# A change to a kernel

A Trainium2 kernel in raw Bass. Each change is traced through the code before it is run; then its result is given, and at the end why.

## The kernel

This version passes the check below. Parts that the changes do not touch are left out, as marked.

~~~python
from contextlib import ExitStack
import numpy as np
import concourse.bass as bass
from concourse import mybir
F32 = mybir.dt.float32
F32R = mybir.dt.float32r
F16 = mybir.dt.float16
I32 = mybir.dt.int32
U32 = mybir.dt.uint32
U8 = mybir.dt.uint8
ALU = mybir.AluOpType
ACT = mybir.ActivationFunctionType
AX = mybir.AxisListType
P = 128
B, S, D = 8, 256, 512
T = B * S
NT = T // P
TPB = S // P
DC = D // P
NH, HD = 16, 32
HG = P // HD
E, K, I = 64, 8, 192
NBLK = T * K // P + E
# ... lines 24 to 28 left out
F, FC = 1408, 1408 // P
# ... lines 30 to 32 left out
class Steps:
    def __init__(self, nc, ctx, name, names, lag=4):
        self.sem, self.names, self.lag, self.at = ctx.enter_context(nc.semaphore(name)), names, lag, 0
    def start(self, eng):
        eng.sem_inc(self.sem, self.lag * len(self.names))
    def done(self, ins, name):
        assert self.names[self.at] == name, (self.names[self.at], name)
        self.at = (self.at + 1) % len(self.names)
        ins.then_inc(self.sem, 1)
    def value(self, unit, name):
        return (unit + self.lag) * len(self.names) + self.names.index(name) + 1
    def wait(self, eng, unit, name):
        eng.wait_ge(self.sem, self.value(unit, name))
# ... lines 46 to 48 left out
    def __init__(self, nc, ctx, name, eng=None):
        self.sem, self.n, self.eng = ctx.enter_context(nc.semaphore(name)), 0, eng
# ... lines 51 to 54 left out
def project(nc, x_in, ctxT_in, wT_in, rows_in, X, qT, kT, V, ident):
    with ExitStack() as ctx:
        sb = lambda name, shape, dt=F32: ctx.enter_context(nc.sbuf_tensor(name, shape, dt))
        ps = lambda name, shape, dt=F32: ctx.enter_context(nc.psum_tensor(name, shape, dt))
        sem = lambda name: ctx.enter_context(nc.semaphore(name))
        W = sb("proj_w", [P, 3, DC, D])
        rows = sb("proj_rows", [P, 5, D])
# ... lines 62 to 69 left out
        pxT, pk, pq, pv, pkT, pqT = [ps(n, [P, D]) for n in ("pxT", "pk", "pq", "pv", "pkT", "pqT")]
# ... lines 71 to 75 left out
        pe = Steps(nc, ctx, "p_pe", ["xT", "k", "q", "v", "kT", "qT"])
        dve = Steps(nc, ctx, "p_dve", ["xT", "kb", "qb", "kr", "kn", "qr", "qn", "vb"])
        act = Steps(nc, ctx, "p_act", ["ksq", "ksd", "qsq", "qsd", "kT", "qT"])
        pool = Steps(nc, ctx, "p_pool", ["xc", "lnc", "xn"])
        block = ctx.enter_context(nc.Block())
        @block.sync
        def _(eng):
            for n in range(4):
                eng.dma_start(X[:, 4 * n:4 * n + 4, :],
                              x_in.rearrange("(n t p) d -> n p t d", p=P, t=4)[n]).then_inc(s_x[n], 16)
            eng.dma_start(W[:, 1, :, :], wT_in[1]).then_inc(s_w[1], 16)
            with eng.Fori(0, NT // 2) as i:
                for par in range(2):
                    t = i * 2 + par
                    pe.wait(eng, t - 2, "v")
                    eng.dma_start(ctxT[:, par, :, :], ctxT_in[t, :, :, :]).then_inc(s_c[par], 16)
        @block.scalar
        def _(eng):
            act.start(eng)
            eng.dma_start(W[:, 0, :, :], wT_in[0]).then_inc(s_w[0], 16)
            eng.dma_start(rows[:, :, :], rows_in[0:5, :].unsqueeze(0).to_broadcast([P, 5, D])).then_inc(s_rows, 16)
# ... lines 97 to 100 left out
            with eng.Fori(0, NT) as t:
                for x, psum, sbuf in (("k", kb, kms), ("q", qb, qms)):
# ... lines 103 to 106 left out
                    act.done(eng.activation(sq[:, :], psum[:, :], ACT.Square, accum_out=sbuf[:, 0:1]), x + "sq")
                    act.wait(eng, t, x + "sq")
                    act.done(eng.activation(sbuf[:, 1:2], sbuf[:, 0:1], ACT.Sqrt, bias=eps[:, 0:1], scale=1.0 / D), x + "sd")
                for x, psum, dst in (("k", pkT, kT), ("q", pqT, qT)):
                    pe.wait(eng, t, x + "T")
                    act.done(eng.activation(dst[:, :, bass.ts(t, P)], psum[:, :].rearrange("p (c n) -> p c n", c=DC),
                                            ACT.Copy), x + "T")
        @block.gpsimd
        def _(eng):
            pool.start(eng)
            eng.memset(ident[:, :], 0.0).then_inc(s_id, 1)
            eng.wait_ge(s_id, 1)
            eng.affine_select(out=ident[:, :], in_=ident[:, :], compare_op=ALU.not_equal, fill=1.0, base=0,
                              pattern=[[-1, P]], channel_multiplier=1).then_inc(s_id, 1)
            eng.wait_ge(s_ln, 1)
            with eng.Fori(0, NT // 2) as i:
                for par in range(2):
                    t = i * 2 + par
                    pool.wait(eng, t - 1, "xn")
                    pool.done(eng.tensor_copy(xc[:, :], X[:, t, :]), "xc")
# ... lines 127 to 130 left out
                    pool.done(eng.tensor_scalar(xn[:, par, :], xc[:, :], lnc[:, 0:1], lnc[:, 1:2], ALU.mult, ALU.add), "xn")
        @block.tensor
        def _(eng):
            pe.start(eng)
            eng.wait_ge(s_id, 2)
            for s in s_w:
                eng.wait_ge(s, 16)
            with eng.Fori(0, NT // 2) as i:
                for par in range(2):
                    t = i * 2 + par
                    pool.wait(eng, t, "xn")
                    dve.wait(eng, t - 1, "xT")
                    for c in range(DC):
                        m = eng.transpose(pxT[:, bass.ts(c, P)], xn[:, par, bass.ts(c, P)], ident[:, :])
                    pe.done(m, "xT")
                    eng.wait_ge(s_c[par], 16 * (i + 1))
                    for x, psum, lhs, w, free in (("k", pk, ctxT, 1, "kb"), ("q", pq, xnT, 0, "qb"), ("v", pv, ctxT, 2, "vb")):
                        if x == "q":
                            dve.wait(eng, t, "xT")
                        dve.wait(eng, t - 1, free)
                        for c in range(DC):
                            m = eng.matmul(psum[:, :], lhs[:, par, c, :], W[:, w, c, :], start=c == 0, stop=c == DC - 1)
                        pe.done(m, x)
                    for x, psum, src in (("k", pkT, kn), ("q", pqT, qn)):
                        dve.wait(eng, t, x + "n")
                        act.wait(eng, t - 1, x + "T")
                        for c in range(DC):
                            m = eng.transpose(psum[:, bass.ts(c, P)], src[:, bass.ts(c, P)], ident[:, :])
                        pe.done(m, x + "T")
        @block.vector
        def _(eng):
            dve.start(eng)
            link = Chain(nc, ctx, "p_link", eng)
            for t in range(NT):
                if t % 4 == 0:
                    eng.wait_ge(s_x[t // 4], 16)
                    apart(eng, s_apart)
                last = eng.bn_stats(stats[:, t, :], X[:, t, :])
            link(last)
            for t in range(NT):
                last = eng.bn_aggr(mv[:, t, :], stats[:, t, :])
            link(last)
            link(eng.tensor_scalar_add(mv[:, :, 1], mv[:, :, 1], LN_EPS))
            eng.sem_inc(s_mv, 1)
            eng.wait_ge(s_sd, 1)
            link(eng.reciprocal(rstd, rstd))
            eng.scalar_tensor_tensor(shift, mv[:, :, 0], -1.0, rstd, ALU.mult, ALU.mult).then_inc(s_ln, 1)
            eng.wait_ge(s_rows, 16)
            link(eng.tensor_scalar_mul(rows[:, 3, :], rows[:, 3, :], -HD ** -0.5))
            link(eng.memset(eps[:, :], RMS_EPS))
            eng.sem_inc(s_eps, 1)
            with eng.Fori(0, NT // 2) as i:
                for par in range(2):
                    t = i * 2 + par
                    pe.wait(eng, t, "xT")
                    pe.wait(eng, t - 2, "q")
                    dve.done(eng.tensor_copy(xnT[:, par, :, :], pxT[:, :].rearrange("p (c n) -> p c n", c=DC)), "xT")
                    for x, psum, dst, bias in (("k", pk, kb, 2), ("q", pq, qb, 0)):
                        pe.wait(eng, t, x)
                        act.wait(eng, t - 1, x + "sq")
                        dve.done(eng.tensor_tensor(dst[:, :], psum[:, :], rows[:, bias, :], ALU.add), x + "b")
                    for x, src, root, inv, dst, w in (("k", kb, kms, krs, kn, 3), ("q", qb, qms, qrs, qn, 1)):
                        act.wait(eng, t, x + "sd")
                        dve.done(eng.reciprocal(inv[:, :], root[:, 1:2]), x + "r")
                        dve.wait(eng, t, x + "r")
                        pe.wait(eng, t - 1, x + "T")
                        dve.done(eng.scalar_tensor_tensor(dst[:, :], src[:, :], inv[:, 0:1], rows[:, w, :],
                                                          ALU.mult, ALU.mult), x + "n")
# ... lines 199 to 221 stand in the diff
        @block.sync
        def _(eng):
            rest = y_dram.rearrange("(n p) d -> n p d", p=P)[T * K // P:NBLK]
            eng.wait_ge(s_zero, 1)
            for n in range(NBLK - T * K // P):
                eng.dma_start(rest[n], zero[:, :]).then_inc(s_rest, 16)
            half = DC * F
            eng.dma_start(ffn_gu[:, 0:half], a["ffn_gT"].rearrange("p c f -> p (c f)")).then_inc(s_words, 16)
            eng.dma_start(ffn_gu[:, half:2 * half], a["ffn_uT"].rearrange("p c f -> p (c f)")).then_inc(s_words, 16)
            eng.dma_start(ffn_d, a["ffn_dT"].rearrange("p f d -> p (f d)")).then_inc(s_words, 16)
# ... lines 232 to 241 stand in the diff
                actT.wait(eng, u, "T3")
        @block.tensor
        def _(eng):
# ... lines 245 to 338 stand in the diff
        for u in range(unroll):
            one(i * unroll + u, u, lambda k: True)
    for t in range(n - peel, n):
        one(t, t % unroll, lambda k, t=t: t + k < n)
def route(nc, a, h_dram, X, qT, L, mask, m8, ident):
    with ExitStack() as ctx:
        sb = lambda name, shape, dt=F32: ctx.enter_context(nc.sbuf_tensor(name, shape, dt))
        ps = lambda name, shape, dt=F32: ctx.enter_context(nc.psum_tensor(name, shape, dt))
        sem = lambda name: ctx.enter_context(nc.semaphore(name))
        Wo, ob, Wr = sb("wo", [P, DC, D]), sb("ob", [P, D]), sb("router_w", [P, DC, E])
        oT, add, h, hT = sb("oT", [P, 2, DC, P]), sb("add", [P, D]), sb("h", [P, 2, D]), sb("hT", [P, 2, DC, P])
        stats, mv, lnp = sb("ln2_stats", [P, NT, 6]), sb("ln2_mv", [P, NT, 2]), sb("ln2_scale_shift", [P, NT, 2])
        logit, rest, top = sb("logit", [P, E]), sb("rest", [P, E]), sb("top", [P, K])
        po, ph, pl = [ps(f"po{i}", [P, D]) for i in range(2)], [ps(f"ph{i}", [P, D]) for i in range(2)], [ps(f"pl{i}", [P, E]) for i in range(2)]
        s_w, s_ob, s_r, s_h = sem("r_w"), sem("r_ob"), sem("r_r"), [sem(f"r_h{i}") for i in range(2)]
        s_apart, s_var, s_root, s_ln = sem("r_apart"), sem("r_var"), sem("r_root"), sem("r_ln")
        pool = Steps(nc, ctx, "r_pool", ["oT"])
        peO, peH, peL = Steps(nc, ctx, "r_peO", ["o"]), Steps(nc, ctx, "r_peH", ["hT"]), Steps(nc, ctx, "r_peL", ["l"])
        dveA = Steps(nc, ctx, "r_dveA", ["add", "x", "stats"])
        dveH = Steps(nc, ctx, "r_dveH", ["hT"])
        dveB = Steps(nc, ctx, "r_dveB", ["l", "top", "rest", "mask", "L", "m8"])
        act = Steps(nc, ctx, "r_act", ["h"])
        block = ctx.enter_context(nc.Block())
        @block.sync
        def _(eng):
            eng.dma_start(Wo[:, :, :], a["attn_wT"][3]).then_inc(s_w, 16)
            eng.dma_start(ob[:, :], a["rows"][5:6, :].to_broadcast([P, D])).then_inc(s_ob, 16)
            eng.dma_start(Wr[:, :, :], a["router_wT"]).then_inc(s_r, 16)
            def one(t, u, later):
                act.wait(eng, t, "h")
                eng.dma_start(h_dram[bass.ts(t, P), :], h[:, u, :]).then_inc(s_h[u], 16)
            by_unit(eng, one, NT, 2, 0)
            for s in s_h:
                eng.wait_ge(s, 16 * NT // 2)
        @block.gpsimd
        def _(eng):
            pool.start(eng)
            def one(t, u, later):
                peO.wait(eng, t - 2, "o")
                pool.done(eng.tensor_copy(oT[:, u, :, :], qT[:, :, bass.ts(t, P)]), "oT")
            by_unit(eng, one, NT, 2, 0)
        @block.tensor
        def _(eng):
            for x in (peO, peH, peL):
                x.start(eng)
            eng.wait_ge(s_w, 16)
            def project_out(t, u, later):
                pool.wait(eng, t, "oT")
                dveA.wait(eng, t - 2, "add")
                for c in range(DC):
                    m = eng.matmul(po[u][:, :], oT[:, u, c, :], Wo[:, c, :], start=c == 0, stop=c == DC - 1)
                peO.done(m, "o")
            by_unit(eng, project_out, NT, 2, 0)
            def turn(t, u):
                act.wait(eng, t, "h")
                dveH.wait(eng, t - 2, "hT")
                for c in range(DC):
                    m = eng.transpose(ph[u][:, bass.ts(c, P)], h[:, u, bass.ts(c, P)], ident[:, :])
                peH.done(m, "hT")
            turn(0, 0)
            eng.wait_ge(s_r, 16)
            def one(t, u, later):
                if later(1):
                    turn(t + 1, 1 - u)
# ... lines 403 to 409 left out
        def _(eng):
# ... lines 411 to 414 left out
            def norm(t, u):
                peH.wait(eng, t - 2, "hT")
                act.done(eng.activation(h[:, u, :], X[:, t, :], ACT.Identity, bias=lnp[:, t, 1:2], scale=lnp[:, t, 0:1]), "h")
# ... lines 418 to 424 left out
        def _(eng):
# ... lines 426 to 429 left out
            def residual(t, u, later):
                peO.wait(eng, t, "o")
                dveA.done(eng.tensor_tensor(add[:, :], po[u][:, :], ob[:, :], ALU.add), "add")
                dveA.wait(eng, t, "add")
                dveA.done(eng.tensor_tensor(X[:, t, :], X[:, t, :], add[:, :], ALU.add), "x")
                dveA.wait(eng, t, "x")
                apart(eng, s_apart)
                dveA.done(eng.bn_stats(stats[:, t, :], X[:, t, :]), "stats")
# ... lines 438 to 444 left out
            def turned(t, u):
                peH.wait(eng, t, "hT")
                peL.wait(eng, t - 2, "l")
                dveH.done(eng.tensor_copy(hT[:, u, :, :], ph[u][:, :].rearrange("p (c n) -> p c n", c=DC)), "hT")
            turned(0, 0)
            def one(t, u, later):
                if later(1):
                    turned(t + 1, 1 - u)
# ... lines 453 to 466 left out
def place(nc, a, W, Wgu, ffn_gu, s_ffn, L, mask, m8, slot8, w8, blk_tok, endb, blk_tab, tab_dram):
    with ExitStack() as ctx:
        sb = lambda name, shape, dt=F32: ctx.enter_context(nc.sbuf_tensor(name, shape, dt))
        ps = lambda name, shape, dt=F32: ctx.enter_context(nc.psum_tensor(name, shape, dt))
        sem = lambda name: ctx.enter_context(nc.semaphore(name))
        mask16, before, ones16 = sb("mask16", [P, NT * E], F16), sb("before", [P, P], F16), sb("ones16", [P, P], F16)
        total, inv = sb("total", [P, NT]), sb("winv", [P, NT])
        pre = sb("pre", [P, NT + 1, E])
        cnt_i, nblk, one_e, first, end = sb("cnt_i", [P, E], I32), sb("nblk", [P, E]), sb("one_e", [P, E]), sb("first", [P, E]), sb("end", [P, E])
        key, key8, hit = sb("key", [P, NT, E]), sb("key8", [P, NT, K]), sb("hit", [P, NT, E])
# ... lines 477 to 483 left out
        le = sb("le", [P, E])
        prank, pcnt = [ps(f"prank{i}", [P, 512]) for i in range(2)], [ps(f"pcnt{i}", [P, 512]) for i in range(2)]
        plist = ps("plist", [P, NTAB])
        s_exp, s_iota, s_rank, s_m16, s_tab, s_tab2, s_ls = sem("l_exp"), sem("l_iota"), sem("l_rank"), sem("l_m16"), sem("l_tab"), sem("l_tab2"), sem("l_ls")
        s_lsub, s_apart = sem("l_lsub"), sem("l_apart")
        dveP = Steps(nc, ctx, "l_dveP", ["pre"])
        dveH = Steps(nc, ctx, "l_dveH", [f"h{k}" for k in range(K)])
        peL = Steps(nc, ctx, "l_peL", [f"l{k}" for k in range(K)])
        dual = lambda t, banks: banks[t // 8][:, bass.ts(t % 8, E)]
        block = ctx.enter_context(nc.Block())
        @block.gpsimd
        def _(eng):
# ... lines 496 to 512 left out
        def _(eng):
# ... lines 514 to 516 left out
            for i in range(2):
                eng.matmul(prank[i][:, :], before[:, :], mask16[:, bass.ts(i, 512)], start=True, stop=True)
                m = eng.matmul(pcnt[i][:, :], ones16[:, :], mask16[:, bass.ts(i, 512)], start=True, stop=True)
# ... lines 520 to 530 left out
        def _(eng):
            eng.wait_ge(s_lsub, 1)
            eng.activation(L[:, :, :], L[:, :, :], ACT.Exp).then_inc(s_exp, 1)
# ... lines 534 to 537 left out
        def _(eng):
# ... lines 539 to 555 left out
        def _(eng):
# ... lines 557 to 561 left out
            link(eng.tensor_tensor(L[:, :, :], L[:, :, :], m8[:, :, 0:1].to_broadcast([P, NT, E]), ALU.subtract))
# ... lines 563 to 573 left out
            link(eng.tensor_tensor_scan(end[:, :], one_e[:, :], nblk[:, :], 0.0, ALU.mult, ALU.add))
            link(eng.tensor_copy(endb[:, :], end[:, :]))
            link(eng.tensor_tensor(first[:, :], end[:, :], nblk[:, :], ALU.subtract))
            link(eng.tensor_scalar_mul(first[:, :], first[:, :], float(P)))
            eng.wait_ge(s_iota, 1)
            for i in range(2):
                for prev in range(2):
                    link(eng.tensor_scalar(le[:, :], end[:, :], b_f[:, i, prev:prev + 1], None, ALU.is_le))
                    link(eng.reduce_sum(be[:, i, prev:prev + 1], le[:, :], axis=AX.X))
            link(eng.tensor_scalar_min(be[:, :, :], be[:, :, :], float(E - 1)))
            link(eng.tensor_copy(tab[:, :, 0], be[:, :, 0]))
            link(eng.tensor_tensor(new[:, :], be[:, :, 0], be[:, :, 1], ALU.subtract))
            link(eng.tensor_tensor(new[:, :], new[:, :], be[:, :, 0], ALU.mult))
            link(eng.tensor_scalar(be[:, :, 0], be[:, :, 0], float(E - NWB), None, ALU.is_le))
            link(eng.tensor_tensor(tab[:, :, 1], new[:, :], be[:, :, 0], ALU.mult))
            eng.sem_inc(s_tab, 1)
            for i in range(2):
                half = slice(i * 8, i * 8 + 8)
                link(eng.tensor_tensor(key[:, half, :], prank[i][:, :].rearrange("p (t e) -> p t e", e=E), pre[:, half, :], ALU.add))
            link(eng.tensor_tensor(key[:, :, :], key[:, :, :], first[:, :].unsqueeze(1).to_broadcast([P, NT, E]), ALU.add))
            link(eng.tensor_scalar(key[:, :, :], key[:, :, :], -1.0, SLOT_TOP, ALU.mult, ALU.add))
            link(eng.tensor_tensor(key[:, :, :], key[:, :, :], mask[:, :, :], ALU.mult))
# ... lines 596 to 598 left out
            link(eng.tensor_scalar(slot_f[:, :, :], key8[:, :, :], -1.0, SLOT_TOP, ALU.mult, ALU.add))
# ... lines 600 to 605 left out
            with eng.Fori(0, NT) as t:
                for k in range(K):
                    peL.wait(eng, t - 1, f"l{k}")
                    eng.tensor_scalar(hotr[:, k, :], it_row[:, :], row_f[:, t, k:k + 1], None, ALU.is_equal)
                    dveH.done(eng.tensor_scalar(hotb[:, k, :], it_blk[:, :], blk_f[:, t, k:k + 1], tok[:, bass.ds(t, 1)],
                                                ALU.is_equal, ALU.mult), f"h{k}")
# ... lines 612 to 614 left out
            link(eng.tensor_tensor(L[:, :, :], L[:, :, :], mask[:, :, :], ALU.mult))
            link(eng.reduce_sum(total[:, :], L[:, :, :], axis=AX.X))
            link(eng.reciprocal(inv[:, :], total[:, :]))
            link(eng.tensor_tensor(L[:, :, :], L[:, :, :], inv[:, :].unsqueeze(2).to_broadcast([P, NT, E]), ALU.mult))
            for k in range(K):
                link(eng.tensor_tensor(hit[:, :, :], key[:, :, :], key8[:, :, k:k + 1].to_broadcast([P, NT, E]), ALU.is_equal))
                link(eng.tensor_tensor(hit[:, :, :], hit[:, :, :], L[:, :, :], ALU.mult))
                link(eng.reduce_sum(w8[:, :, k], hit[:, :, :], axis=AX.X))
class ExpertWeights:
    def __init__(self, nc, ctx, a):
        sb = lambda name, shape, dt=F32: ctx.enter_context(nc.sbuf_tensor(name, shape, dt))
# ... lines 626 to 628 left out
        self.gu = [sb(f"wgu_{h}", [P, NWB * DC, 2 * I], F32R) for h in ("high", "low")]
        self.d = [sb(f"wd_{h}", [P, NWB * 2, D], F32R) for h in ("high", "low")]
# ... lines 631 to 639 left out
    def high_gu(self, eng, n, buf):
        eng.wait_ge(self.s_raw, n + 1)
        at = bass.ds(buf * DC, DC)
        eng.activation(self.gu[0][:, at, :], self.raw_gu[:, at, :], ACT.Copy).then_inc(self.s_high_gu, 1)
    def high_d(self, eng, n, buf):
        eng.wait_ge(self.s_raw, n + 1)
        at = bass.ds(buf * 2, 2)
        eng.activation(self.d[0][:, at, :], self.raw_d[:, at, :], ACT.Copy).then_inc(self.s_high_d, 1)
# ... lines 648 to 655 left out
    def raw_free(self, eng, n, s_apart):
        for low in (self.s_low_gu, self.s_low_d):
            eng.wait_ge(low, n + 1)
# ... lines 659 to 661 left out
def used_groups(eng, endb):
    end = eng.value_load(endb[0:1, E - 1:E], min_val=T * K // P, max_val=NBLK)
    return eng.snap((end + GB - 1) // GB, min_val=T * K // P // GB, max_val=NBLK // GB)
def norm_scales(nc, ctx, name, eng, link, mv, lnp, s_var, s_root):
# ... lines 666 to 668 left out
    link(eng.reciprocal(lnp[:, :, 0], lnp[:, :, 0]))
    link(eng.scalar_tensor_tensor(lnp[:, :, 1], mv[:, :, 0], -1.0, lnp[:, :, 0], ALU.mult, ALU.mult))
def experts(nc, h_dram, y_dram, W, Wgu, ffn_d, spares, low_bits, s_ffn, blk_tok, endb, blk_tab, ident):
    with ExitStack() as ctx:
        sb = lambda name, shape, dt=F32: ctx.enter_context(nc.sbuf_tensor(name, shape, dt))
        ps = lambda name, shape, dt=F32: ctx.enter_context(nc.psum_tensor(name, shape, dt))
# ... lines 675 to 680 left out
        px, pg, ph, py = [[ps(f"m_{n}{i}", [P, D]) for i in range(2)] for n in ("x", "g", "h", "y")]
# ... lines 682 to 685 left out
        s_words, dveD = [sem(f"m_words{r}") for r in range(len(rounds))], Steps(nc, ctx, "m_dveD", ["words"])
        peX, peG = Steps(nc, ctx, "m_peX", ["xT"]), Steps(nc, ctx, "m_peG", ["g"])
        peH, peY = Steps(nc, ctx, "m_peH", ["hT"]), Steps(nc, ctx, "m_peY", ["y"])
        dveX, dveH, dveT = Steps(nc, ctx, "m_dveX", ["xTl"]), Steps(nc, ctx, "m_dveH", ["h"]), Steps(nc, ctx, "m_dveT", ["hTc", "hTl"])
        actX, actS = Steps(nc, ctx, "m_actX", ["xTh"]), Steps(nc, ctx, "m_actS", ["silu"])
        actT, actY = Steps(nc, ctx, "m_actT", ["hTh"]), Steps(nc, ctx, "m_actY", ["y"])
        poolI = Steps(nc, ctx, "m_poolI", ["idx"])
        dveB = Steps(nc, ctx, "m_dveB", ["bits"])
        block = ctx.enter_context(nc.Block())
        THREE = ((0, 0), (0, 1), (1, 0))
        def entry(eng, b):
            e = eng.value_load(blk_tab[0:1, bass.ds((b + 2) * 2, 1)], min_val=0, max_val=E - 1)
            return e, eng.snap(e % NWB, min_val=0, max_val=NWB - 1)
        def begun(eng, b, most=E - NWB):
            return eng.value_load(blk_tab[0:1, bass.ds((b + 2) * 2 + 1, 1)], min_val=0, max_val=most)
        def split_next(eng, e, first, part):
            with eng.If(e > 0):
                n = e + (NWB - 1)
                peY.wait(eng, first - 1, "y")
                part(eng, n, n % NWB)
        @block.sync
        def _(eng):
            def one(b, u):
                e = begun(eng, b)
                actY.wait(eng, b, "y")
                eng.dma_start(y_dram[bass.ts(b, P), :], y[:, u % 2, :]).then_inc(s_y[u % 2], 16)
                with eng.If(e > 0):
                    with eng.If(e < E - NWB):
                        W.landed(eng, W.s_landing[NWB], e + 1)
                        with eng.If(e < E - NWB - 1):
                            W.raw_free(eng, e + 1, s_apart)
                            W.load(eng, begun(eng, b, E - NWB - 2) + (NWB + 1), (e + 1) % NWB, W.s_landing[NWB])
# ... lines 718 to 720 left out
            for r, chunks in enumerate(rounds):
                if r > 0:
                    dveD.wait(eng, chunks[0] - 1, "words")
                for n, f in enumerate(chunks):
                    eng.dma_start(held[:, n, :], ffn_d[:, bass.ts(f, D)]).then_inc(s_words[r], 16)
# ... lines 726 to 734 left out
        def _(eng):
            poolI.start(eng)
            def name(i, half):
                poolI.done(eng.tensor_copy(idx[half][:, :], blk_tok[:, bass.ds(i * GB, GB)]), "idx")
            def gather(i, u, half):
# ... lines 740 to 743 left out
                eng.indirect_dma_start(xg[:, u, :].bitcast(F32), None, h_dram, bass.IndirectOffsetOnAxis(ap=idx[half][:, u:u + 1], axis=0)).then_inc(s_g[u], 16)
# ... lines 745 to 749 left out
            with eng.Fori(0, NBLK // GB // 2) as n:
                for half in range(2):
                    i = n * 2 + half
                    with eng.If(i < groups):
                        for u in range(GB):
                            eng.wait_ge(s_g[u], (i + 1) * 16)
                            gather(i + 1, u, 1 - half)
                        name(i + 2, half)
# ... lines 758 to 761 left out
        def _(eng):
            for x in (peX, peG, peH, peY):
                x.start(eng)
            def turn(b, u, n):
                eng.wait_ge(s_g[u], n * 16)
                dveX.wait(eng, b - 2, "xTl")
                for c in range(DC):
                    m = eng.transpose(px[u % 2][:, bass.ts(c, P)].bitcast(F32R), xg[:, u, bass.ts(c, P)], identr[:, :])
                peX.done(m, "xT")
# ... lines 771 to 781 left out
            def turn_hidden(b, u):
                par = u % 2
                dveH.wait(eng, b, "h")
                dveT.wait(eng, b - 2, "hTl")
                eng.transpose(ph[par][:, 0:P], hid[:, par, 0:P], ident[:, :])
                peH.done(eng.transpose(ph[par][0:IB, P:2 * P], hid[:, par, P:I], ident[:, :]), "hT")
            def down(b, u, e, buf):
                par = u % 2
                W.ready_d(eng, e)
                dveT.wait(eng, b, "hTl")
                actY.wait(eng, b - 2, "y")
                (high, low), at = W.d, buf * 2
                for n, (left, right) in enumerate(((hidTm[:, par, 0, :], high[:, at, :]), (hidTm[:, par, 0, :], low[:, at, :]),
                                                   (hidTm[:, par, 1, :], high[:, at + 1, :]), (hidTm[:, par, 1, :], low[:, at + 1, :]),
                                                   (hidTl[:, par, :], high[:, at, :]))):
                    m = eng.matmul(py[par][:, :], left, right, start=n == 0, stop=n == 4)
# ... lines 798 to 800 left out
            turn(0, 0, 1)
            turn(1, 1, 1)
            e, buf = entry(eng, 0)
            gate_up(0, 0, e, buf, needs(0, e))
            def one(i, u, before, following):
                b = i * GB + u
                needed = needs(b + 1, following[0])
                turn(b + 2, (u + 2) % GB, i + 1 + (u + 2) // GB)
# ... lines 809 to 822 left out
            def taken():
                return [(eng.snap(e, min_val=0, max_val=E - 1), eng.snap(buf, min_val=0, max_val=NWB - 1)) for e, buf in kept]
# ... lines 825 to 829 left out
            down(eng.snap(used * GB - 1, min_val=T * K // P - 1, max_val=NBLK - 1), GB - 1, *taken()[0])
        @block.vector
        def _(eng):
            for x in (dveX, dveH, dveT):
# ... lines 834 to 836 left out
            def turned(b, u):
                actX.wait(eng, b, "xTh")
                peG.wait(eng, b - 2, "g")
                dveX.done(eng.tensor_tensor(xT[1][:, u % 2, :, :], px[u % 2][:, :].rearrange("p (c n) -> p c n", c=DC),
                                            xT[0][:, u % 2, :, :].bitcast(F32), ALU.subtract), "xTl")
            def hidden(b, u):
                actS.wait(eng, b, "silu")
                peH.wait(eng, b - 2, "hT")
                dveH.done(eng.tensor_tensor(hid[:, u % 2, :], pg[u % 2][:, I:2 * I], act_g[:, u % 2, :], ALU.mult), "h")
            def lows(b, u):
                par = u % 2
                actT.wait(eng, b, "hTh")
                peY.wait(eng, b - 2, "y")
                dveT.done(eng.tensor_tensor(hidTl[:, par, :], ph[par][:, 0:P], hidTm[:, par, 0, :].bitcast(F32), ALU.subtract), "hTc")
                dveT.done(eng.tensor_tensor(hidTm[IB:P, par, 1, :], ph[par][0:IB, P:2 * P], hidTm[0:IB, par, 1, :].bitcast(F32), ALU.subtract), "hTl")
# ... lines 852 to 855 left out
            eng.tensor_copy(identr[:, :], ident[:, :]).then_inc(s_identr, 1)
# ... lines 857 to 859 left out
            turned(0, 0)
            turned(1, 1)
            hidden(0, 0)
            def one(b, u, before):
                turned(b + 2, u + 2)
# ... lines 865 to 870 left out
            def group(i):
# ... lines 872 to 874 left out
                with eng.If(i < 2 * FC):
                    dveB.wait(eng, i - 1, "bits")
                    dveB.done(eng.tensor_tensor(low_bits[:, :], low_bits[:, :], all_bits[:, bass.ts(eng.snap(i % (2 * FC), min_val=0, max_val=2 * FC - 1), D)], ALU.bitwise_or), "bits")
# ... lines 878 to 893 left out
        def _(eng):
            for x in (actX, actS, actT, actY):
                x.start(eng)
            def turned(b, u):
                peX.wait(eng, b, "xT")
                peG.wait(eng, b - 2, "g")
                actX.done(eng.activation(xT[0][:, u % 2, :, :], px[u % 2][:, :].rearrange("p (c n) -> p c n", c=DC), ACT.Copy), "xTh")
# ... lines 901 to 904 left out
            def highs(b, u):
                peH.wait(eng, b, "hT")
                peY.wait(eng, b - 2, "y")
                dveT.wait(eng, b - 2, "hTl")
                actT.done(eng.activation(hidTm[:, u % 2, :, :], ph[u % 2][:, 0:2 * P].rearrange("p (c n) -> p c n", c=2), ACT.Copy), "hTh")
            def out(b, u, stored):
# ... lines 911 to 913 left out
                actY.done(eng.activation(y[:, u % 2, :], py[u % 2][:, :], ACT.Copy), "y")
            def one(i, u, before, first):
                b = i * GB + u
                turned(b + 2, u + 2)
# ... lines 918 to 922 left out
                if not (first and u == 0):
                    out(b - 1, (u - 1) % GB, None if first and u < 3 else i * 32 + (u + 1) // 2 * 16)
                return e
            turned(0, 0)
            turned(1, 1)
            silu(0, 0)
            used = used_groups(eng, endb)
            def group(i, first):
                before = begun(eng, i * GB - 2)
                for u in range(GB):
                    before = one(i, u, before, first)
# ... lines 934 to 937 left out
            last = eng.snap(used * GB - 1, min_val=T * K // P - 1, max_val=NBLK - 1)
            out(last, GB - 1, eng.snap(used * 32, min_val=T * K // P * 8, max_val=NBLK * 8))
def finish(nc, a, out, y_dram, X, spares, spare, slot8, w8, Wgu, Wdn, ffn_d, low_bits, s_ffn, ident):
# ... lines 941 to 945 left out
    with ExitStack() as ctx:
        sb = lambda name, shape, dt=F32: ctx.enter_context(nc.sbuf_tensor(name, shape, dt))
        ps = lambda name, shape, dt=F32: ctx.enter_context(nc.psum_tensor(name, shape, dt))
        sem = lambda name: ctx.enter_context(nc.semaphore(name))
        G = sb("G", [P, TPB, K, D])
        memT, mem = sb("memT_sb", [P, DC, S]), sb("mem_sb", [P, TPB, D])
        open8, neg, valid = sb("mask_b", [P, B, S], U8), sb("neg", [P, S]), sb("valid", [P, B])
# ... lines 953 to 956 left out
        x4T = [sb(f"x4T_{h}", [P, DC, S], F32R) for h in ("high", "low")]
        score, nmax, tot, inv = sb("score", [P, TPB, S]), sb("nmax", [P, TPB, 2]), sb("mtot", [P, TPB]), sb("minv", [P, TPB])
        pr, prT = sb("mp", [P, TPB, S]), sb("mpT", [P, TPB, TPB, P])
        gs, us, ds_ = sb("gate_s", [P, FC]), sb("up_s", [P, FC]), sb("down_s", [P, D])
        gl, hid, o = sb("gl", [P, 2, S]), sb("f_hid", [P, 2, S]), sb("f_o", [P, TPB, D])
        hT = [sb(f"hT_{h}", [P, FC, S], F32R) for h in ("high", "low")]
        ones, minus_half = sb("f_ones", [P, 1]), sb("minus_half", [P, TPB])
        odd_f, odd, exact = sb("odd_f", [P, D]), sb("odd", [P, 1]), sb("exact", [1, 1], I32)
        px, pgu, py = [[ps(f"f_{n}{i}", [P, D]) for i in range(2)] for n in ("x", "g", "y")]
        psc, ppT = ps("f_sc", [P, TPB, S]), ps("f_pT", [P, TPB, S])
        s_g, s_m, s_s, s_apart = [[sem(f"f_g{i}_{k}") for k in range(K)] for i in TI], sem("f_m"), sem("f_s"), sem("f_apart")
# ... lines 968 to 970 left out
        poolH = Steps(nc, ctx, "f_poolH", [f"l{f}" for f in fs])
        poolR, poolR4 = Steps(nc, ctx, "f_poolR", ["eps", "rstd"]), Steps(nc, ctx, "f_poolR4", ["eps4", "rstd4"])
        peC = Steps(nc, ctx, "f_peC", each("x3T", "s", "pT", "r", "x4T"))
        peG, peY = Steps(nc, ctx, "f_peG", [f"g{f}" for f in fs]), Steps(nc, ctx, "f_peY", each("y"))
        dveA = Steps(nc, ctx, "f_dveA", [f"k{k}_{i}" for k in range(K) for i in TI] + each("st", "mv") + ["shift"])
        dveC = Steps(nc, ctx, "f_dveC", ["neg"] + each("sc", "max", "nmax", "inv", "invv", "x", "st4", "mv4") + ["shift4"] + each("x4Tl"))
        dveH = Steps(nc, ctx, "f_dveH", [f"h{f}" for f in fs])
        dveY = Steps(nc, ctx, "f_dveY", [n for i in TI for n in (f"s{i}", f"o{i}")])
        actC = Steps(nc, ctx, "f_actC", each("n", "x3T", "e", "pT") + each("n4_", "x4Th"))
        actG, actH = Steps(nc, ctx, "f_actG", [f"g{f}" for f in fs]), Steps(nc, ctx, "f_actH", [f"h{f}" for f in fs])
        block = ctx.enter_context(nc.Block())
        def by_batch(eng, one):
            with eng.Fori(0, B - 2) as b:
                one(b, True, True)
            one(B - 2, True, False)
            one(B - 1, False, False)
        @block.sync
        def _(eng):
            eng.dma_start(open8[:, :, :], a["mask"].unsqueeze(0).to_broadcast([P, B, S])).then_inc(s_m, 16)
            for s in s_o:
                eng.sem_inc(s, 16)
            def load(b):
                eng.dma_start(memT[:, :, :], a["memT"][:, b, :, :]).then_inc(s_mem, 16)
                eng.dma_start(mem[:, :, :], a["mem"][:, bass.ts(b, TPB), :]).then_inc(s_mem, 16)
# ... lines 995 to 997 left out
            eng.dma_start(ds_[:, :], a["down_s"].unsqueeze(0).to_broadcast([P, D])).then_inc(s_s, 16)
            dveA.wait(eng, 0, f"k{K - 1}_{TPB - 1}")
# ... lines 1000 to 1002 left out
            def one(b, more, more2):
# ... lines 1004 to 1006 left out
                for i in TI:
                    dveY.wait(eng, b, f"o{i}")
                    eng.dma_start(out[bass.ts(b * TPB + i, P), :], o[:, i, :]).then_inc(s_o[i], 16)
            by_batch(eng, one)
            for s in s_o:
                eng.wait_ge(s, 16 * (B + 1))
        @block.gpsimd
        def _(eng):
# ... lines 1015 to 1017 left out
            def gather(b, which):
                for i, k in which:
                    if b > 0:
                        dveA.wait(eng, b - 1, f"k{k}_{i}")
                        apart(eng, s_apart)
                    t = b * TPB + i
                    eng.indirect_dma_start(G[:, i, k, :], None, y_dram,
                                           bass.IndirectOffsetOnAxis(ap=slot8[:, t, k:k + 1], axis=0)).then_inc(s_g[i][k], 16)
            def low(b, f):
# ... lines 1027 to 1046 left out
            for b in range(B):
                n = 0
                for f in fs:
                    low(b, f)
                    if b < B - 3:
                        gather(b + 3, places[n:n + GATHERS.get(f, 0)])
                        n += GATHERS.get(f, 0)
                if b < B - 1:
                    deviations_4(b + 1)
                if b < B - 2:
                    deviations_a(b + 2)
                if b < B - 3:
                    gather(b + 3, places[n:])
        @block.tensor
        def _(eng):
            for x in (peC, peG, peY):
                x.start(eng)
            def turn(b, step, ready):
                for i in TI:
                    actC.wait(eng, b, f"{ready}{i}")
                    if step == "x3T":
                        dveC.wait(eng, b - 1, f"x4Tl{i}")
                    else:
                        dveC.wait(eng, b, f"x{i}")
                    for c in range(DC):
                        m = eng.transpose(px[i][:, bass.ts(c, P)], xn[:, i, bass.ts(c, P)], ident[:, :])
                    peC.done(m, f"{step}{i}")
# ... lines 1074 to 1081 left out
            def turn_probs(b):
                for i in TI:
                    actC.wait(eng, b, f"e{i}")
                    actC.wait(eng, b - 1, f"pT{TPB - 1}")
                    for kt in range(TPB):
                        m = eng.transpose(ppT[:, i, bass.ts(kt, P)], pr[:, i, bass.ts(kt, P)], ident[:, :])
                    peC.done(m, f"pT{i}")
            def read(b):
                for i in TI:
                    actC.wait(eng, b, f"pT{i}")
                    for kt in range(TPB):
                        m = eng.matmul(px[i][:, :], prT[:, i, kt, :], mem[:, kt, :], start=kt == 0, stop=kt == TPB - 1)
# ... lines 1094 to 1096 left out
            turn(0, "x3T", "n")
# ... lines 1098 to 1103 left out
            turn(0, "x4T", "n4_")
            def gate_up(b, more, way):
                beside = {2: lambda: turn(b + 1, "x3T", "n"), 4: lambda: scores(b + 1), 7: lambda: turn_probs(b + 1), 9: lambda: read(b + 1)}
                for f in fs:
# ... lines 1108 to 1113 left out
                    for n in range(2):
                        for c in range(DC):
                            for part, x in enumerate(x4T):
                                m = eng.matmul(pgu[f % 2][:, bass.ts(n, S)], Wgu[:, n, c, bass.ts(f, P)].bitcast(way), x[:, c, :].bitcast(way),
                                               start=c == 0 and part == 0, stop=c == DC - 1 and part == 1)
                    peG.done(m, f"g{f}")
            def down(b, more, way):
                eng.wait_ge(s_ffn, 32)
                for at, (i, f) in enumerate(downs):
                    if more and at == TURN_AT:
                        turn(b + 1, "x4T", "n4_")
# ... lines 1125 to 1128 left out
                    for part, h in enumerate(hT):
                        m = eng.matmul(py[i][:, :], h[:, f, bass.ts(i, P)].bitcast(way), Wdn[:, f, :].bitcast(way),
# ... lines 1131 to 1138 left out
            def batches(way):
                with eng.Fori(0, B - 1) as b:
                    one(b, True, way)
                one(B - 1, False, way)
# ... lines 1143 to 1150 left out
        def _(eng):
# ... lines 1152 to 1156 left out
            link(eng.tensor_reduce(valid[:, :], open8[:, :, :], axis=AX.X, op=ALU.max))
            def add_expert(b, i, k):
                t = b * TPB + i
                if k > 0:
                    dveA.wait(eng, b, f"k{k - 1}_{i}")
# ... lines 1162 to 1194 left out
            def inverses(b):
# ... lines 1196 to 1198 left out
                for i in TI:
                    dveC.wait(eng, b, f"inv{i}")
# ... lines 1201 to 1210 left out
            def low(b):
# ... lines 1212 to 1279 left out
        def _(eng):
# ... lines 1281 to 1298 left out
            def exps(b):
                for i in TI:
                    dveC.wait(eng, b, f"nmax{i}")
                    peC.wait(eng, b - 1, f"pT{i}")
                    dveC.wait(eng, b - 1, f"inv{i}")
                    actC.done(eng.activation(pr[:, i, :], score[:, i, :], ACT.Exp, bias=nmax[:, i, 1:2], accum_out=tot[:, i:i + 1]), f"e{i}")
            def turned_probs(b):
                peC.wait(eng, b, f"pT{TPB - 1}")
# ... lines 1307 to 1340 left out
def build(nc, a, out):
# ... lines 1342 to 1345 left out
    with ExitStack() as ctx:
        sb = lambda name, shape, dt=F32, ctx=ctx: ctx.enter_context(nc.sbuf_tensor(name, shape, dt))
        X, ident = sb("X", [P, NT, D]), sb("ident", [P, P])
# ... lines 1349 to 1355 left out
        with ExitStack() as first:
            qT, kT, V = sb("qT", [P, DC, T], ctx=first), sb("kT", [P, DC, T], ctx=first), sb("V", [P, NT, D], ctx=first)
# ... lines 1358 to 1403 left out
~~~

## The check

Each version is built for the chip and then run in the instruction-level simulator with its race detector on. The run must end, and the outputs must be finite and agree with the reference within bounds. A version can fail by a data race, a semaphore race, a deadlock, NaN or inf, wrong values, a read of memory that it has not written, or a refusal by the build. The simulator fills memory that was never written with NaN and refuses most reads of bytes that still belong to an earlier tile.

## Change 1, to the kernel above

~~~diff
--- before.py
+++ after.py
@@ -199,23 +199,25 @@
                     pe.wait(eng, t, "v")
                     dve.done(eng.tensor_tensor(V[:, t, :], pv[:, :], rows[:, 4, :], ALU.add), "vb")
 def attend(nc, a, qT, kT, V, ident, y_dram, ffn_gu, ffn_d):
-    GH, UNITS = range(HG), B * DC
-    SLOTS = UNITS * HG
-    slots = range(SLOTS + HG * 3)
+    GH, PAIR, UNITS = range(HG), 2, B * DC
+    PAIRS = HG // PAIR
+    SLOTS, BUFS = UNITS * PAIRS, 4
+    slots = range(SLOTS + 5)
     with ExitStack() as ctx:
         sb = lambda name, shape, dt=F32: ctx.enter_context(nc.sbuf_tensor(name, shape, dt))
         ps = lambda name, shape, dt=F32: ctx.enter_context(nc.psum_tensor(name, shape, dt))
-        low, tot, inv = sb("low", [P, 2, HG, TPB]), sb("tot", [P, 2, HG, TPB]), sb("inv", [P, 2, HG, TPB])
-        prob = sb("prob", [P, 2, HG, TPB, S])
+        low, tot, inv = [sb(n, [P, BUFS, PAIR, TPB]) for n in ("low", "tot", "inv")]
+        prob = sb("prob", [P, BUFS, PAIR, TPB, S])
         probT = sb("probT", [P, 2, HG, TPB, S])
-        pS = [ps(f"pS{j}", [P, TPB, S]) for j in GH]
-        pT = [ps(f"pT{j}", [P, TPB, S]) for j in range(2)]
+        pS = [ps(f"pS{i}", [P, PAIR, TPB, S]) for i in range(2)]
+        pT = [ps(f"pT{j}", [P, TPB, S]) for j in range(PAIR)]
         pO = [ps(f"pO{j}", [P, S]) for j in range(2)]
-        peS, peT, peO = Steps(nc, ctx, "a_peS", ["S"], 8), Steps(nc, ctx, "a_peT", ["T"], 8), Steps(nc, ctx, "a_peO", ["O"])
+        peS, peO = Steps(nc, ctx, "a_peS", ["S"]), Steps(nc, ctx, "a_peO", ["O"])
+        peT = Steps(nc, ctx, "a_peT", ["T0", "T1"])
         dveM, dveR = Steps(nc, ctx, "a_dveM", ["M"]), Steps(nc, ctx, "a_dveR", ["R"])
         dveT, actT = Steps(nc, ctx, "a_dveT", ["T0", "T1", "T2"]), Steps(nc, ctx, "a_actT", ["T3"])
-        actE, actO = Steps(nc, ctx, "a_actE", ["E"], 8), Steps(nc, ctx, "a_actO", ["O"])
-        poolN = Steps(nc, ctx, "a_poolN", ["N"], 8)
+        actE, actO = Steps(nc, ctx, "a_actE", ["E"]), Steps(nc, ctx, "a_actO", ["O"])
+        poolN = Steps(nc, ctx, "a_poolN", ["N0", "N1"])
         zero, s_zero, s_rest = sb("zero", [P, D]), ctx.enter_context(nc.semaphore("a_zero")), ctx.enter_context(nc.semaphore("a_rest"))
         s_words = ctx.enter_context(nc.semaphore("a_words"))
         block = ctx.enter_context(nc.Block())
@@ -232,10 +234,9 @@
             eng.wait_ge(s_rest, 16 * (NBLK - T * K // P))
             eng.wait_ge(s_words, 48)
         def place_of(s):
-            u, j = divmod(s, HG)
-            return u, j, u % 2, u // DC, u % DC
-        def turned(eng, s):
-            u, j = divmod(s, HG)
+            u, x = divmod(s, PAIRS)
+            return u, x, u // DC, u % DC
+        def turned(eng, u, j):
             if j < HG - 1:
                 dveT.wait(eng, u, f"T{j}")
             else:
@@ -245,94 +246,96 @@
             for x in (peS, peT, peO):
                 x.start(eng)
             def scores(s):
-                u, j, par, b, g = place_of(s)
-                rows = bass.ts(j, HD)
-                actE.wait(eng, s - HG, "E")
+                u, x, b, g = place_of(s)
+                actE.wait(eng, s - 2, "E")
                 for h in range(TPB):
-                    m = eng.matmul(pS[j][:, h, :], qT[rows, g, b * S + h * P:b * S + (h + 1) * P], kT[rows, g, bass.ts(b, S)], start=True, stop=True)
+                    for i in range(PAIR):
+                        rows = bass.ts(x * PAIR + i, HD)
+                        m = eng.matmul(pS[s % 2][:, i, h, :], qT[rows, g, b * S + h * P:b * S + (h + 1) * P], kT[rows, g, bass.ts(b, S)],
+                                       start=True, stop=True)
                 peS.done(m, "S")
             def turn(s):
-                u, j, par, b, g = place_of(s)
-                poolN.wait(eng, s, "N")
-                if s >= 2:
-                    turned(eng, s - 2)
-                for kt in range(TPB):
-                    for h in range(TPB):
-                        m = eng.transpose(pT[j % 2][:, kt, bass.ts(h, P)], prob[:, par, j, h, bass.ts(kt, P)], ident[:, :])
-                peT.done(m, "T")
+                u, x, b, g = place_of(s)
+                for i in range(PAIR):
+                    poolN.wait(eng, s, f"N{i}")
+                    turned(eng, (s - 1) // PAIRS, (s - 1) % PAIRS * PAIR + i)
+                    for kt in range(TPB):
+                        for h in range(TPB):
+                            m = eng.transpose(pT[i][:, kt, bass.ts(h, P)], prob[:, s % BUFS, i, h, bass.ts(kt, P)], ident[:, :])
+                    peT.done(m, f"T{i}")
             def products(u):
-                par, b, g = u % 2, u // DC, u % DC
+                b, g = u // DC, u % DC
                 actO.wait(eng, u - 2, "O")
                 for j in GH:
-                    turned(eng, u * HG + j)
+                    turned(eng, u, j)
                 for kt in range(TPB):
                     for j in GH:
-                        m = eng.matmul(pO[par][bass.ts(j, HD), :], V[:, b * TPB + kt, g * P + j * HD:g * P + (j + 1) * HD],
-                                       probT[:, par, j, kt, :], start=kt == 0, stop=kt == TPB - 1)
+                        m = eng.matmul(pO[u % 2][bass.ts(j, HD), :], V[:, b * TPB + kt, g * P + j * HD:g * P + (j + 1) * HD],
+                                       probT[:, u % 2, j, kt, :], start=kt == 0, stop=kt == TPB - 1)
                 peO.done(m, "O")
             for s in slots:
-                u, j = divmod(s, HG)
                 if s < SLOTS:
                     scores(s)
-                if j == 2 and 0 <= u - 2 < UNITS:
-                    products(u - 2)
-                if 0 <= s - HG < SLOTS:
-                    turn(s - HG)
+                if s % PAIRS == 1 and 0 <= s // PAIRS - 2 < UNITS:
+                    products(s // PAIRS - 2)
+                if 0 <= s - 2 < SLOTS:
+                    turn(s - 2)
         @block.vector
         def _(eng):
             for x in (dveM, dveR, dveT):
                 x.start(eng)
             for s in slots:
-                u, j, par, b, g = place_of(s)
-                if s % 2 == 1 and 0 <= s - 3 < SLOTS:
-                    first = s - 3
-                    _, j0, par0, _, _ = place_of(first)
-                    actE.wait(eng, first + 1, "E")
-                    poolN.wait(eng, first + 1 - 2 * HG, "N")
-                    dveR.done(eng.reciprocal(inv[:, par0, j0:j0 + 2, :], tot[:, par0, j0:j0 + 2, :]), "R")
                 if s < SLOTS:
                     peS.wait(eng, s, "S")
-                    actE.wait(eng, s - 2 * HG, "E")
-                    dveM.done(eng.tensor_reduce(low[:, par, j, :], pS[j][:, :, :], axis=AX.X, op=ALU.min), "M")
-                c = s - 5
-                if 0 <= c < SLOTS and c % HG < HG - 1:
-                    v, i, half, _, _ = place_of(c)
-                    peT.wait(eng, c, "T")
-                    peO.wait(eng, v - 2, "O")
-                    dveT.done(eng.tensor_copy(probT[:, half, i, :, :], pT[i % 2][:, :, :]), f"T{i}")
+                    actE.wait(eng, s - BUFS, "E")
+                    dveM.done(eng.tensor_reduce(low[:, s % BUFS, :, :], pS[s % 2][:, :, :, :], axis=AX.X, op=ALU.min), "M")
+                r = s - 1
+                if 0 <= r < SLOTS:
+                    actE.wait(eng, r, "E")
+                    poolN.wait(eng, r - BUFS, "N1")
+                    dveR.done(eng.reciprocal(inv[:, r % BUFS, :, :], tot[:, r % BUFS, :, :]), "R")
+                c = s - 2
+                if 0 <= c < SLOTS:
+                    u, x, b, g = place_of(c)
+                    for i in range(PAIR):
+                        j = x * PAIR + i
+                        if j < HG - 1:
+                            peT.wait(eng, c, f"T{i}")
+                            peO.wait(eng, u - 2, "O")
+                            dveT.done(eng.tensor_copy(probT[:, u % 2, j, :, :], pT[i][:, :, :]), f"T{j}")
         @block.scalar
         def _(eng):
             for x in (actE, actT, actO):
                 x.start(eng)
             for s in slots:
-                u, j, par, b, g = place_of(s)
+                c = s - 3
+                if 0 <= c < SLOTS and c % PAIRS == PAIRS - 1:
+                    u, x, b, g = place_of(c)
+                    peT.wait(eng, c, f"T{PAIR - 1}")
+                    peO.wait(eng, u - 2, "O")
+                    actT.done(eng.activation(probT[:, u % 2, HG - 1, :, :], pT[PAIR - 1][:, :, :], ACT.Copy), "T3")
                 if s < SLOTS:
                     dveM.wait(eng, s, "M")
-                    peT.wait(eng, s - 2 * HG, "T")
-                    dveR.wait(eng, s // 2 - HG, "R")
-                    for h in range(TPB):
-                        e = eng.activation(prob[:, par, j, h, :], pS[j][:, h, :], ACT.Exp, bias=low[:, par, j, h:h + 1],
-                                           scale=-1.0, accum_out=tot[:, par, j, h:h + 1])
+                    peT.wait(eng, s - BUFS, f"T{PAIR - 1}")
+                    dveR.wait(eng, s - BUFS, "R")
+                    for i in range(PAIR):
+                        for h in range(TPB):
+                            e = eng.activation(prob[:, s % BUFS, i, h, :], pS[s % 2][:, i, h, :], ACT.Exp, bias=low[:, s % BUFS, i, h:h + 1],
+                                               scale=-1.0, accum_out=tot[:, s % BUFS, i, h:h + 1])
                     actE.done(e, "E")
-                c = s - HG
-                if 0 <= c < SLOTS and c % HG == HG - 1:
-                    v, i, half, _, _ = place_of(c)
-                    peT.wait(eng, c, "T")
-                    peO.wait(eng, v - 2, "O")
-                    actT.done(eng.activation(probT[:, half, i, :, :], pT[i % 2][:, :, :], ACT.Copy), "T3")
-                if j == HG - 1 and 0 <= u - 2 < UNITS:
-                    v = u - 2
-                    peO.wait(eng, v, "O")
-                    actO.done(eng.activation(qT[:, v % DC, bass.ts(v // DC, S)], pO[v % 2][:, :], ACT.Copy), "O")
+                if s % PAIRS == 0 and 0 <= s // PAIRS - 3 < UNITS:
+                    u = s // PAIRS - 3
+                    peO.wait(eng, u, "O")
+                    actO.done(eng.activation(qT[:, u % DC, bass.ts(u // DC, S)], pO[u % 2][:, :], ACT.Copy), "O")
         @block.gpsimd
         def _(eng):
             poolN.start(eng)
             eng.memset(zero[:, :], 0.0).then_inc(s_zero, 1)
             for s in range(SLOTS):
-                u, j, par, b, g = place_of(s)
-                dveR.wait(eng, s // 2, "R")
-                w = prob[:, par, j, :, :]
-                poolN.done(eng.tensor_tensor(w, w, inv[:, par, j, :].unsqueeze(2).to_broadcast([P, TPB, S]), ALU.mult), "N")
+                dveR.wait(eng, s, "R")
+                for i in range(PAIR):
+                    w = prob[:, s % BUFS, i, :, :]
+                    poolN.done(eng.tensor_tensor(w, w, inv[:, s % BUFS, i, :].unsqueeze(2).to_broadcast([P, TPB, S]), ALU.mult), f"N{i}")
 def by_unit(eng, one, n, unroll, peel):
     assert (n - peel) % unroll == 0 and peel % unroll == 0
     with eng.Fori(0, (n - peel) // unroll) as i:
~~~

### Trace

1. The hunks in diff order.
- Constants and tiles: `PAIR` = 2, `PAIRS` = 2, `SLOTS` = 64, `BUFS` = 4, `slots` = 0..68. `low`/`tot`/`inv`/`prob` are indexed by slot mod 4, `pS` becomes two tiles of [P,2,2,256], and `pT` is indexed by `i`.
- Semaphores: `peT` gets T0,T1 and `poolN` gets N0,N1. Lag 8 becomes 4 on `peS`, `peT`, `actE`, `poolN`.
- `place_of` and `turned` get new signatures.
- PE: scores by pair, turn by pair, products moved to odd slots.
- DVE: M, then R of s-1, then copies of s-2.
- ACT: T3 of s-3 first, then E, then the output copy.
- Pool: two multiplies per slot.

2. Space. Old `prob` is 2·4·2·256·4 = 16384 bytes per partition, and new is 4·2·2·256·4 = 16384. The small tiles hold 16 elements each before and after. `pS` was 4 × 2 KiB and is now 2 × 4 KiB; `pT` and `pO` keep their sizes. Nothing grows.

3. Does a score matmul cross a bank, or do two row tiles share one? `pS[s % 2][:, i, h, :]` lies at byte i·2048 + h·1024 and is 1024 bytes long, so i selects the bank. The row tile is x·2+i with x = s%2, so each of the four banks only ever receives scores from one row tile j. The Trainium skill (PSUM page) warns of two row tiles writing one bank; the h-outer, i-inner order alternates tiles but also alternates banks. `start=True` at h=1 clears bits for h=0 but not its data, and nothing accumulates there. Closed.

4. Is one DVE read of `pS[s % 2][:, :, :, :]` legal? It spans two banks. The advanced-details page of the Trainium skill says trn2 lets one instruction read multiple PSUM banks. The output `low[:, s % BUFS, :, :]` is [P,2,2], matching a reduction of the last axis of [P,2,2,256]. There is one PSUM input and the output is in SBUF.

5. First-trip semaphore values. Start gives lag·len.
- `actE.wait(0-2)`: value 3, start 4. At s=2 the value is 5, which is E(0) done. `actE.wait(0-4)` is 1.
- `peT.wait(-4,"T1")`: 0·2+2 = 2, start 8.
- `poolN.wait` first occurs at r=0 with unit -4: N1 is 2, start 8.
- `dveR.wait(-4)` is 1.
- `turned` at s=0: (-1)//2 = -1 and (-1)%2 = 1, so j = 2,3. `dveT` value is 3·3+3 = 12 with start 12; `actT` is 4 with start 4. Both are met.
No negative unit falls below -lag, so the smaller lag still suffices.

6. Do the `done` names come in list order? `peT` does T0,T1 per slot; Pool does N0,N1. `dveT` at c=2u does T0,T1 and at c=2u+1 does T2, with j=3 skipped by `if j < HG - 1`. `actT` does T3 for odd c. The assertion in `done` holds throughout.

7. Reuse of `pS`. scores(s) waits E(s-2), the last of four activations on a strict FIFO engine. E(s-2) itself waited for M(s-2). M(s) waits `peS` at the last matmul, and matmuls complete in program order. Both readers are covered. M(s) and E(s-1) touch different tiles, and E(s) follows M(s), so no two engines meet in one of these banks.

8. Reuse of the four-deep buffers, at s=10 (index 2, previous user 6).
- `low`: M(10) waits E(6), its reader.
- `tot`: E(10) waits R(6), its reader.
- `prob`: E(10) waits peT(6,T1). The transposes of slot 6 waited N0 and N1, so both pool writes are also behind it.
- `inv`: R(10) waits N1(6), the second of two multiplies; does that cover N0(6)? The Trainium skill warns that Pool cores do not synchronise between instructions, but each core takes its own share in order, so N1 complete on all cores implies N0 complete. Each core reads only its own partitions.
N(10) waits R(10), which waited E(10), so its `prob` data exists.

9. Reuse of `pT`. turn(s) for each i waits the copy of slot s-1 of the same i. At s=6: (5//2, 1·2+i) gives unit 2, T2 on DVE for `pT[0]` and T3 on ACT for `pT[1]`. At s=7: unit 3, T0 and T1 on DVE. These are the actual previous readers. Consumers wait `peT` T{i} or T1 of the same slot.

10. `probT` and `pO`. Copies of unit u wait products(u-2); products(u) wait all four copies and actO(u-2). Could `pO0` and `pO1` share a bank while ACT reads one? Each is 1 KiB, and products(u+1) are not ordered after actO(u). The old code had that as well: products(v+1) waited T3, which ACT issues before actO(v). Their shapes and the 12 KiB allocated ahead of them in this scope are unchanged, so the layout question is the same one the passing run met. How the allocator spaces them is not printed.

11. Is there a cycle? PE at slot s runs scores(s), products if s is odd, then turn(s-2). turn(s-2) needs R(s-2) in DVE slot s-1, copies of s-3 in DVE slot s-1, and T3 of s-3 at the head of ACT slot s. That T3 needs turn(s-3), in PE slot s-1. DVE's copies in slot s need turn(s-2), but M(s) and R(s-1) come before them and need only scores(s) and E(s-1). E(s) needs M(s), turn(s-4) from PE slot s-2, and R(s-4). Had T3 stood after E(s), E would still need only earlier turns; as placed there is even more room. products(u) at PE slot 2u+5 need T3 of c=2u+1 at ACT slot 2u+4. actO(u) at ACT slot 2u+6 needs PE slot 2u+5. Copies of unit u first occur at DVE slot 2u+2 and need products(u-2) at PE slot 2u+1. Every edge goes to an earlier slot or an earlier point of the same one, so there is no cycle.

12. Last trips. turn(63) is at s=65, copies of 63 at DVE s=65, and T3 of 63 at s=66. products(31) occur at 67 (67//2-2 = 31) and actO(31) at 68 (34-3). `slots` ends at 68, so nothing is cut off. The `< UNITS` and `< SLOTS` guards keep out extras.

13. Does `actO` overwrite `qT` still needed? It writes chunk u%4 of batch u//4, which only scores of unit u read. `peO(u)` comes later on PE than those scores. Closed.

14. Values. E uses scale -1 and bias the minimum of the negated scores, with each (i,h) pairing its own `low` and `tot` column. The multiply uses `inv[:, s % BUFS, i, :]` over TPB. products take `probT[:, u % 2, j, kt, :]`, stored under j = x·2+i. Head order is preserved.

15. Forecast. The riskiest new access is the two-bank score tile, shared by PE, DVE and ACT with only two buffers. `actE.wait(eng, s - 2, "E")` closes it. No fault was found; the remaining doubt is builder treatment of a PSUM tile of two banks. The version should pass.

Verdict before the run: it passes the check (chance of passing: 88 in 100).

### Result

The version passed the check. It also gave the right result on a Trainium2 chip.

## Why change 1 passed

A near version failed with a data race:

~~~text
PsumBankConflict: PSUM bank conflict (core 0): DVE READ(pS) and the earlier PE WRITE(pS) both use PSUM bank 0, partitions 0-31, and nothing orders them: the earlier instruction is PE instruction #389 and engine DVE is only synchronized with PE instructions through #388.
Prior Instruction I-673 :  PE Matmult wait:S[a_actE]>=4 out=[dt.float32@pS_set+256:[[2048, 128], [1, 256]]] in=[dt.float32@kT_set:[[8192, 32], [1, 256]], dt.float32@qT_set+128:[[8192, 32], [1, 128]]] start_tensor_calc=True stop_tensor_calc=True tile_size=(32, 128) tile_position=(0, 0) 
[cut]
~~~

From that version to this one (the hunks that bear on the fault; 2 others are left out):

~~~diff
--- before.py
+++ after.py
@@ -200,20 +200,21 @@
                     dve.done(eng.tensor_tensor(V[:, t, :], pv[:, :], rows[:, 4, :], ALU.add), "vb")
 def attend(nc, a, qT, kT, V, ident, y_dram, ffn_gu, ffn_d):
-    GH, UNITS = range(HG), B * DC
-    SLOTS, BUFS, PAIR = UNITS * TPB, 4, HG // 2
-    slots = range(SLOTS + 4)
+    GH, PAIR, UNITS = range(HG), 2, B * DC
+    PAIRS = HG // PAIR
+    SLOTS, BUFS = UNITS * PAIRS, 4
+    slots = range(SLOTS + 5)
     with ExitStack() as ctx:
         sb = lambda name, shape, dt=F32: ctx.enter_context(nc.sbuf_tensor(name, shape, dt))
         ps = lambda name, shape, dt=F32: ctx.enter_context(nc.psum_tensor(name, shape, dt))
-        low, tot, inv = sb("low", [P, BUFS, HG]), sb("tot", [P, BUFS, HG]), sb("inv", [P, BUFS, HG])
-        prob = sb("prob", [P, BUFS, HG, S])
-        probT = sb("probT", [P, 2, HG, TPB, TPB, P])
-        pS = ps("pS", [P, HG, TPB, S])
-        pT = [ps(f"pT{i}", [P, PAIR, TPB, P]) for i in range(2)]
+        low, tot, inv = [sb(n, [P, BUFS, PAIR, TPB]) for n in ("low", "tot", "inv")]
+        prob = sb("prob", [P, BUFS, PAIR, TPB, S])
+        probT = sb("probT", [P, 2, HG, TPB, S])
+        pS = [ps(f"pS{i}", [P, PAIR, TPB, S]) for i in range(2)]
+        pT = [ps(f"pT{j}", [P, TPB, S]) for j in range(PAIR)]
         pO = [ps(f"pO{j}", [P, S]) for j in range(2)]
         peS, peO = Steps(nc, ctx, "a_peS", ["S"]), Steps(nc, ctx, "a_peO", ["O"])
         peT = Steps(nc, ctx, "a_peT", ["T0", "T1"])
         dveM, dveR = Steps(nc, ctx, "a_dveM", ["M"]), Steps(nc, ctx, "a_dveR", ["R"])
-        dveT, actT = Steps(nc, ctx, "a_dveT", ["T00", "T01", "T10"]), Steps(nc, ctx, "a_actT", ["T11"])
+        dveT, actT = Steps(nc, ctx, "a_dveT", ["T0", "T1", "T2"]), Steps(nc, ctx, "a_actT", ["T3"])
         actE, actO = Steps(nc, ctx, "a_actE", ["E"]), Steps(nc, ctx, "a_actO", ["O"])
         poolN = Steps(nc, ctx, "a_poolN", ["N0", "N1"])
@@ -247,34 +247,36 @@
                 x.start(eng)
             def scores(s):
-                u, h, b, g = place_of(s)
+                u, x, b, g = place_of(s)
                 actE.wait(eng, s - 2, "E")
-                for j in GH:
-                    rows = bass.ts(j, HD)
-                    m = eng.matmul(pS[:, j, s % TPB, :], qT[rows, g, b * S + h * P:b * S + (h + 1) * P], kT[rows, g, bass.ts(b, S)], start=True, stop=True)
+                for h in range(TPB):
+                    for i in range(PAIR):
+                        rows = bass.ts(x * PAIR + i, HD)
+                        m = eng.matmul(pS[s % 2][:, i, h, :], qT[rows, g, b * S + h * P:b * S + (h + 1) * P], kT[rows, g, bass.ts(b, S)],
+                                       start=True, stop=True)
                 peS.done(m, "S")
             def turn(s):
-                for x in range(2):
-                    poolN.wait(eng, s, f"N{x}")
-                    turned(eng, s - 1, x)
-                    for j in range(PAIR):
-                        for kt in range(TPB):
-                            m = eng.transpose(pT[x][:, j, kt, :], prob[:, s % BUFS, x * PAIR + j, bass.ts(kt, P)], ident[:, :])
-                    peT.done(m, f"T{x}")
+                u, x, b, g = place_of(s)
+                for i in range(PAIR):
+                    poolN.wait(eng, s, f"N{i}")
+                    turned(eng, (s - 1) // PAIRS, (s - 1) % PAIRS * PAIR + i)
+                    for kt in range(TPB):
+                        for h in range(TPB):
+                            m = eng.transpose(pT[i][:, kt, bass.ts(h, P)], prob[:, s % BUFS, i, h, bass.ts(kt, P)], ident[:, :])
+                    peT.done(m, f"T{i}")
             def products(u):
                 b, g = u // DC, u % DC
                 actO.wait(eng, u - 2, "O")
-                for h in range(TPB):
-                    for x in range(2):
-                        turned(eng, u * TPB + h, x)
+                for j in GH:
+                    turned(eng, u, j)
                 for kt in range(TPB):
                     for j in GH:
                         m = eng.matmul(pO[u % 2][bass.ts(j, HD), :], V[:, b * TPB + kt, g * P + j * HD:g * P + (j + 1) * HD],
-                                       probT[:, u % 2, j, kt, :, :], start=kt == 0, stop=kt == TPB - 1)
+                                       probT[:, u % 2, j, kt, :], start=kt == 0, stop=kt == TPB - 1)
                 peO.done(m, "O")
             for s in slots:
                 if s < SLOTS:
                     scores(s)
-                if s % TPB == 0 and s >= 2 * TPB:
-                    products(s // TPB - 2)
+                if s % PAIRS == 1 and 0 <= s // PAIRS - 2 < UNITS:
+                    products(s // PAIRS - 2)
                 if 0 <= s - 2 < SLOTS:
                     turn(s - 2)
@@ -287,18 +289,19 @@
                     peS.wait(eng, s, "S")
                     actE.wait(eng, s - BUFS, "E")
-                    dveM.done(eng.tensor_reduce(low[:, s % BUFS, :], pS[:, :, s % TPB, :], axis=AX.X, op=ALU.min), "M")
+                    dveM.done(eng.tensor_reduce(low[:, s % BUFS, :, :], pS[s % 2][:, :, :, :], axis=AX.X, op=ALU.min), "M")
                 r = s - 1
                 if 0 <= r < SLOTS:
                     actE.wait(eng, r, "E")
                     poolN.wait(eng, r - BUFS, "N1")
-                    dveR.done(eng.reciprocal(inv[:, r % BUFS, :], tot[:, r % BUFS, :]), "R")
+                    dveR.done(eng.reciprocal(inv[:, r % BUFS, :, :], tot[:, r % BUFS, :, :]), "R")
                 c = s - 2
                 if 0 <= c < SLOTS:
-                    u, h, b, g = place_of(c)
-                    for x in range(2):
-                        if (h, x) != (TPB - 1, 1):
-                            peT.wait(eng, c, f"T{x}")
+                    u, x, b, g = place_of(c)
+                    for i in range(PAIR):
+                        j = x * PAIR + i
+                        if j < HG - 1:
+                            peT.wait(eng, c, f"T{i}")
                             peO.wait(eng, u - 2, "O")
-                            dveT.done(eng.tensor_copy(probT[:, u % 2, x * PAIR:(x + 1) * PAIR, :, h, :], pT[x][:, :, :, :]), f"T{h}{x}")
+                            dveT.done(eng.tensor_copy(probT[:, u % 2, j, :, :], pT[i][:, :, :]), f"T{j}")
         @block.scalar
         def _(eng):
@@ -307,19 +310,20 @@
             for s in slots:
                 c = s - 3
-                if 0 <= c < SLOTS and c % TPB == TPB - 1:
-                    u, h, b, g = place_of(c)
-                    peT.wait(eng, c, "T1")
+                if 0 <= c < SLOTS and c % PAIRS == PAIRS - 1:
+                    u, x, b, g = place_of(c)
+                    peT.wait(eng, c, f"T{PAIR - 1}")
                     peO.wait(eng, u - 2, "O")
-                    actT.done(eng.activation(probT[:, u % 2, PAIR:2 * PAIR, :, h, :], pT[1][:, :, :, :], ACT.Copy), "T11")
+                    actT.done(eng.activation(probT[:, u % 2, HG - 1, :, :], pT[PAIR - 1][:, :, :], ACT.Copy), "T3")
                 if s < SLOTS:
                     dveM.wait(eng, s, "M")
-                    peT.wait(eng, s - BUFS, "T1")
+                    peT.wait(eng, s - BUFS, f"T{PAIR - 1}")
                     dveR.wait(eng, s - BUFS, "R")
-                    for j in GH:
-                        e = eng.activation(prob[:, s % BUFS, j, :], pS[:, j, s % TPB, :], ACT.Exp, bias=low[:, s % BUFS, j:j + 1],
-                                           scale=-1.0, accum_out=tot[:, s % BUFS, j:j + 1])
+                    for i in range(PAIR):
+                        for h in range(TPB):
+                            e = eng.activation(prob[:, s % BUFS, i, h, :], pS[s % 2][:, i, h, :], ACT.Exp, bias=low[:, s % BUFS, i, h:h + 1],
+                                               scale=-1.0, accum_out=tot[:, s % BUFS, i, h:h + 1])
                     actE.done(e, "E")
-                if s % TPB == 0 and s >= 2 * TPB:
-                    u = s // TPB - 2
+                if s % PAIRS == 0 and 0 <= s // PAIRS - 3 < UNITS:
+                    u = s // PAIRS - 3
                     peO.wait(eng, u, "O")
                     actO.done(eng.activation(qT[:, u % DC, bass.ts(u // DC, S)], pO[u % 2][:, :], ACT.Copy), "O")
~~~

The easiest place to break was PE filling the next score slot while DVE or ACT still reads the current one. Both versions have the same guard, `actE.wait(eng, s - 2, "E")`, so PE runs one slot ahead by design.

In the near version `pS[:, j, s % TPB, :]` put consecutive slots in the two 1024-byte halves of the same bank. The message's write is at `pS_set+256`, the second half, and waits for `a_actE` >= 4. That is (-1 + 4) + 1, so it is the first matmul of `scores(1)`. The message names DVE only as READ(pS); it is likely M(0), since DVE is synchronized through PE #388, one short of #389. The bytes differ, but the bank and partitions 0-31 are the same.

The rule comes from the message and agrees with the Trainium skill's PSUM page: two engines must be ordered per bank and quadrant, even on disjoint columns.

Here `pS = [ps(f"pS{i}", [P, PAIR, TPB, S]) for i in range(2)]` gives each slot parity two banks of its own. The reads `pS[s % 2]` in M and E use only those. Then the wait on E(s-2), which itself follows M(s-2), covers every reader of the banks being rewritten.

The trace in hindsight. Step 7 decided it: scores(s) waits E(s-2), and M(s) and E(s-1) touch different tiles. The last step credits the wait, but the near version had that wait too; the two separate tiles are what make it enough. Step 3's bank count also holds: slot parity and i select one row tile j per bank. Step 10 left open whether `pO0` and `pO1` share a bank, since `products(u+1)` is not ordered after actO(u); the checker reported no conflict there, though the allocator's spacing is not printed. The doubt about the two-bank tile is settled by the build and by the right result on the chip.

To carry over. When a change lets PE write one PSUM slot ahead of its readers, check that the slots lie in different banks, not merely in different halves of one, and that the reuse wait spans the same distance as the buffers.
